# A change to a kernel

A Trainium2 kernel in Tile for eight cores. Each change is traced through the code before it is run; then its result is given, and at the end why.

## The inputs

From the reference program:

~~~python
kernel_name = 'mk_cond_resid_d2_seqx_r4_3406df'
~~~

The reference program's inputs, by name, type and shape, before any split over the cores:

~~~text
x: bfloat16 [8, 256, 512]
cond_2048: bfloat16 [8, 512]
L0_cond_W_emb: bfloat16 [512, 1024]
L0_cond_b_emb: bfloat16 [1024]
L0_cond_g_norm: bfloat16 [512]
L0_cond_W_qkv: bfloat16 [512, 1536]
L0_cond_g_q: bfloat16 [32]
L0_cond_g_k: bfloat16 [32]
L0_cond_W_out: bfloat16 [512, 512]
L1_cond_Wq: bfloat16 [16, 256, 16]
L1_cond_Wk: bfloat16 [16, 256, 16]
L1_cond_Wv: bfloat16 [16, 256, 16]
L1_cond_Wo: bfloat16 [256, 256]
~~~

## The kernel

This version passes the check below.

~~~python
from contextlib import ExitStack
from concourse import bass, mybir
from concourse.libnrt import (
    PhysicalAddress,
    get_dma_mask_from_physical,
    logical_to_physical_core_id,
)
BF = mybir.dt.bfloat16
F32 = mybir.dt.float32
ACT = mybir.ActivationFunctionType
OP = mybir.AluOpType
AX = mybir.AxisListType
ET = mybir.EngineType
CORES = 8
def input_shard_spec():
    b8 = ("core_a", "core_b", "hbm")
    return {"x": (b8, None, None), "L0_cond_W_emb": (None, b8), "L0_cond_b_emb": (b8,)}
def kernel(tc, ins, outs):
    nc = tc.nc
    out = outs[0]
    x, cond = ins["x"], ins["cond_2048"]
    with ExitStack() as st:
        P = st.enter_context(tc.sbuf_pool(name="sb", bufs=1))
        W = st.enter_context(tc.sbuf_pool(name="work", bufs=3))
        PS = st.enter_context(tc.psum_pool(name="ps", bufs=1))
        PQ = [tc.psum_pool(name=f"pq{i}", bufs=1, side=("left", "right")[i]) for i in range(2)]
        pqs = [p.__enter__() for p in PQ]
        PB = []
        def proj(c):
            return pqs[c // 2].tile([128, 512], F32, name=f"proj{c}", tag=f"proj{c}", bufs=1)
        def pair(dtype=F32):
            n = 512 if dtype == F32 else 1024
            return PS.tile([128, n], dtype, name="pair", tag="pair", bufs=2)
        def av(dtype=F32):
            return PS.tile([128, 512 if dtype == F32 else 1024], dtype, name="av", tag="av", bufs=1)
        def mix(dtype=F32):
            n = 512 if dtype == F32 else 1024
            return PS.tile([128, n], dtype, name="mix", tag="mix", bufs=1)
        every = P.tile([128, CORES, 1024], BF, name="every")
        osb = P.tile([128, 2, 2, 256], BF, name="osb")
        nc.scalar.preload_act_table_set("natural_log_exp_and_others")
        xs = P.tile([128, 2, 512], BF, name="xs")
        gn = P.tile([6, 128], BF, name="gn")
        cond8 = P.tile([8, 512], BF, name="cond8")
        brow = P.tile([1, 128], BF, name="brow")
        hrow = P.tile([1, 512], BF, name="hrow")
        wemb = P.tile([128, 4, 128], BF, name="wemb")
        wqkv = P.tile([128, 4, 1536], BF, name="wqkv")
        wout = P.tile([128, 4, 512], BF, name="wout")
        w1 = P.tile([128, 2, 64], BF, name="w1")
        wo = P.tile([16, 16, 256], BF, name="wo")
        hbc = P.tile([128, 512], BF, name="hbc")
        ident = P.tile([128, 128], BF, name="ident")
        warm = P.tile([128, 512], BF, name="warm")
        eps = P.tile([128, 1], F32, name="eps")
        hsel = P.tile([128, 4], BF, name="hsel")
        ident32 = P.tile([8, 8], F32, name="ident32")
        ones = P.tile([1, 128], BF, name="ones")
        fine1 = P.tile([128, 1], BF, name="fine1")
        ggfine = P.tile([128, 1], BF, name="ggfine")
        ggsq = P.tile([128, 1], F32, name="ggsq")
        hfine = P.tile([128, 1], F32, name="hfine")
        norm16 = P.tile([16, 512], BF, name="norm16")
        norms = P.tile([16, 2], F32, name="norms")
        small = P.tile([16, 1], BF, name="small")
        verdict = P.tile([1, 1], mybir.dt.int32, name="verdict")
        v = P.tile([128, 2, 16, 33], BF, name="v")
        v1 = P.tile([128, 4, 17], BF, name="v1")
        qa = P.tile([128, 512], BF, name="qa")
        ka = P.tile([128, 512], BF, name="ka")
        ssq = P.tile([128, 2], F32, name="ssq")
        rstd = P.tile([128, 2], F32, name="rstd")
        lns = P.tile([128, 2], F32, name="lns")
        xn = P.tile([128, 2, 512], BF, name="xn")
        xT = P.tile([128, 4, 256], BF, name="xT")
        xm = P.tile([128, 4, 256], BF, name="xm")
        cc = P.tile([128, 6], F32, name="cc")
        embT = P.tile([128, 4, 8], BF, name="embT")
        mine = P.tile([8, 128], F32, name="mine")
        modr = P.tile([8, 128], F32, name="modr")
        gg = P.tile([128, 1], F32, name="gg")
        mod = P.tile([128, 8], F32, name="mod")
        amul = P.tile([128, 4], F32, name="amul")
        nbm = P.tile([128, 1], F32, name="nbm")
        b = P.tile([128, 512], F32, name="b")
        hmax = P.tile([128, 1], F32, name="hmax")
        b1 = P.tile([128, 512], BF, name="b1")
        b2 = P.tile([128, 512], BF, name="b2")
        r1 = P.tile([128, 512], F32, name="r1")
        woe = P.tile([16, 256], BF, name="woe")
        acc = P.tile([16, 8, 256], F32, name="acc")
        wq = ins["L0_cond_W_qkv"][:, :].rearrange("(c p) n -> p c n", p=128)
        def load_qk(i, hf):
            s = slice(i * 512 + hf * 256, i * 512 + hf * 256 + 256)
            return nc.sync.dma_start(out=wqkv[:, :, s], in_=wq[:, :, s])
        qk = P.tile([128, 4, 512], BF, name="qk")
        o = P.tile([128, 4, 2, 128], BF, name="o")
        live = {}
        def project(c, halves=(0, 1), ks=(0, 1, 2, 3)):
            if ("pq", c) not in live:
                live["pq", c] = av() if c == 3 else proj(c)
            pq = live["pq", c]
            for i in halves:
                for k in ks:
                    nc.tensor.matmul(pq[:, i * 256:(i + 1) * 256],
                                     wqkv[:, k, i * 512 + c * 128:i * 512 + (c + 1) * 128], xm[:, k, :],
                                     start=(k == 0), stop=(k == 3))
        def evacuate(c):
            raw = live["raw", c] = W.tile([128, 512], F32, name="raw", bufs=4)
            nc.vector.tensor_copy(raw[:], live["pq", c][:])
        def square(c):
            sq = live["sq", c] = W.tile([128, 512], BF, name="sq")
            if c >= 2:
                nc.gpsimd.tensor_tensor(sq[:], live["raw", c][:], live["raw", c][:], OP.mult)
            else:
                nc.scalar.activation(sq[:], live["raw" if c else "pq", c][:], ACT.Square)
        def stats(*cs):
            n = len(cs)
            pss = proj(3) if cs[0] < 2 else av()
            for i, c in enumerate(cs):
                for t in range(4):
                    d = i * 16 + t * 4
                    nc.tensor.matmul(pss[:, d:d + 4], live["sq", c][:, t * 128:(t + 1) * 128], hsel[:], start=True, stop=True)
            rs = W.tile([128, 16 * n], F32, name=f"rs{n}")
            nc.scalar.activation(rs[:], pss[:, 0:16 * n], ACT.Ln, bias=eps[:])
            live["rs", cs[0]] = cs, rs
        def rsqrt(c0):
            cs, rs = live["rs", c0]
            n = len(cs)
            rb = W.tile([128, n, 4, 4, 1], BF, name=f"rb{n}")
            nc.scalar.activation(rb[:].rearrange("p c t h o -> p (c t h o)"), rs[:], ACT.Exp, scale=-0.5)
            for i, c in enumerate(cs):
                live["hl", c] = (rb[:, i],)
        def spread(c):
            pr = live["pr", c] = pair()
            for t in range(4):
                for n, part in enumerate(live["hl", c]):
                    for h in range(4):
                        nc.tensor.matmul(pr[32 * h:32 * h + 32, t * 128:(t + 1) * 128],
                                         part[:, t, h, :].broadcast_to([128, 32]), ident[:],
                                         start=True, stop=True)
        def normalize(c):
            raw, pr = live["raw", c], live["pr", c]
            nc.vector.scalar_tensor_tensor(qk[:, c, 0:256], raw[:, 0:256], gg[:], pr[:, 0:256], OP.mult, OP.mult)
            nc.vector.tensor_tensor(qk[:, c, 256:512], raw[:, 256:512], pr[:, 256:512], OP.mult)
        def values(t, ks):
            if ks[0] == 0:
                live["pv", t] = pair() if t else mix()
            pv = live["pv", t]
            for k in ks:
                nc.tensor.matmul(pv[:], xm[:, k, t * 128:(t + 1) * 128], wqkv[:, k, 1024:1536],
                                 start=(k == 0), stop=(k == 3))
        def keep_values(t):
            nc.vector.tensor_copy(v[:, t, :, 0:32], live["pv", t][:].rearrange("p (h d) -> p h d", d=32))
        def scores(c, p, at, pre=()):
            S = big(at)
            Sv = S[:].rearrange("p (i j q) -> p i j q", i=2, j=2)
            for j in range(2):
                for i in range(2):
                    r = 2 * p + i
                    rr = slice(32 * r, 32 * r + 32)
                    nc.tensor.matmul(Sv[:, i, j, :], qk[rr, c, 256 + j * 128:256 + (j + 1) * 128], qk[rr, c, 0:256],
                                     start=True, stop=True)
            for c0 in pre:
                stats(c0)
            E = W.tile([128, 2, 2, 256], BF, name="E", bufs=7)
            nc.scalar.activation(E[:].rearrange("p i j q -> p (i j q)"), S[:], ACT.Exp, scale=32.0 ** -0.5)
            live["E", c, p] = E
        def weigh(c, p):
            E = live["E", c, p]
            if c == 3:
                live["o", c, p] = av() if p else pair()
            elif p == 0:
                live["o", c, 0] = live["o", c, 1] = pair() if c == 1 else av()
            pov = live["o", c, p][:, 0:264].rearrange("p (t h d) -> p t h d", t=2, h=4)
            for i in range(2):
                r = 2 * p + i
                for t in range(2):
                    for j in range(2):
                        nc.tensor.matmul(pov[:, t, r, :], E[:, i, j, t * 128:(t + 1) * 128], v[:, j, 4 * c + r, :],
                                         start=(j == 0), stop=(j == 1))
        def mean(c, lo, hi):
            n = hi - lo
            pov = live["o", c, lo // 2][:, 0:264].rearrange("p (t h d) -> p t h d", t=2, h=4)
            rz = W.tile([128, 2, n, 1], F32, name=f"rz{n}")
            nc.vector.reciprocal(rz[:], pov[:, :, lo:hi, 32:33])
            nc.vector.tensor_tensor(o[:, c, :, 32 * lo:32 * hi].rearrange("p t (h d) -> p t h d", h=n), pov[:, :, lo:hi, 0:32],
                                    rz[:].broadcast_to([128, 2, n, 32]), OP.mult)
        OG = P.tile([128, 4, 320], BF, name="OG")
        def turn_mm(c):
            pt = live["pt", c] = mix()
            for t in range(2):
                nc.tensor.matmul(pt[:, t * 128:(t + 1) * 128], o[:, c, t, :], ident[:], start=True, stop=True)
            if c < 3:
                for t in range(2):
                    nc.tensor.matmul(pt[:, 256:320], o[:, c, t, :], w1[:, t, :], start=(t == 0), stop=(t == 1))
        def turn_out(c):
            n = 320 if c < 3 else 256
            (nc.scalar.copy if c else nc.vector.tensor_copy)(OG[:, c, 0:n], live["pt", c][:, 0:n])
        def turn(c):
            turn_mm(c)
            turn_out(c)
        def compress(c):
            pg = pair()
            for t in range(2):
                nc.tensor.matmul(pg[:, 0:64], o[:, c, t, :], w1[:, t, :], start=(t == 0), stop=(t == 1))
            nc.vector.tensor_copy(OG[:, c, 256:320], pg[:, 0:64])
        def out_start(*halves):
            if 0 in halves:
                live["y"] = [pair(), pair()]
            for h in halves:
                nc.tensor.matmul(live["y"][h][:], ident[:], xs[:, :, h * 256:h * 256 + 256], start=True, stop=False)
        def out_project(c, halves=(0, 1)):
            for h in halves:
                for t in range(2):
                    nc.tensor.matmul(live["y"][h][:, t * 256:(t + 1) * 256], OG[:, c, t * 128:(t + 1) * 128],
                                     wout[:, c, h * 256:h * 256 + 256], start=False, stop=False)
        with tc.manual_schedule(engines={ET.PE, ET.Activation, ET.DVE, ET.Pool, ET.SP}):
            nc.sync.dma_start(out=xs[:, 0, :], in_=x[0, 0:128, :])
            nc.scalar.dma_start(out=xs[:, 1, :], in_=x[0, 128:256, :])
            nc.sync.dma_start(out=cond8[:], in_=cond[:, :])
            nc.scalar.dma_start(out=brow[:], in_=ins["L0_cond_b_emb"][:].rearrange("(o n) -> o n", o=1))
            nc.sync.dma_start(out=wemb[:], in_=ins["L0_cond_W_emb"][:, :].rearrange("(p k) n -> p k n", k=4))
            nc.scalar.dma_start(out=gn[0:4, :], in_=ins["L0_cond_g_norm"][:].rearrange("(c p) -> c p", p=128))
            for i in range(2):
                load_qk(i, 0)
            for i, n in enumerate(("L0_cond_g_q", "L0_cond_g_k")):
                nc.gpsimd.dma_start(out=gn[4 + i:5 + i, :].rearrange("o (r d) -> o r d", d=32),
                                    in_=ins[n][:].rearrange("(o r d) -> o r d", o=1, r=1).broadcast_to([1, 4, 32]))
            nc.gpsimd.memset(ident[:], 0.0)
            nc.gpsimd.affine_select(out=ident[:], in_=ident[:], compare_op=OP.not_equal, fill=1.0,
                                    base=0, pattern=[[-1, 128]], channel_multiplier=1)
            nc.gpsimd.memset(w1[:], 0.0)
            me = nc.gpsimd.partition_id()
            nc.gpsimd.dma_start(out=hrow[:], in_=cond[bass.ds(me, 1), :])
            nc.vector.memset(warm[:], 0.0)
            nc.vector.memset(ones[:], 1.0)
            nc.vector.memset(fine1[:], 1.0)
            nc.vector.memset(eps[:], 1e-6)
            nc.vector.memset(hsel[:], 0.0)
            for r in range(4):
                nc.vector.memset(hsel[32 * r:32 * r + 32, r:r + 1], 1.0 / 32)
            nc.vector.memset(v[:, :, :, 32:33], 1.0)
            nc.vector.memset(v1[:, :, 16:17], 1.0)
            nc.vector.memset(qa[:], 1.0)
            nc.vector.memset(ka[:], 0.0)
            nc.vector.tensor_copy(ident32[:], ident[0:8, 0:8])
            pw = proj(0)
            def keep(n, cols=512):
                for _ in range(n):
                    nc.tensor.matmul(pw[:, 0:cols], warm[:, 0:128], warm[:, 0:cols], start=True, stop=True)
            keep(5)
            keep(1, 256)
            junk = [W.tile([128, 512], BF, name=f"junk{t}") for t in range(2)]
            nc.scalar.activation(junk[0][:], xs[:, 0, :], ACT.Square, accum_out=ssq[:, 0:1])
            nc.scalar.activation(junk[1][:], xs[:, 1, :], ACT.Square, accum_out=ssq[:, 1:2])
            pc = mix(BF)
            for k in range(4):
                nc.tensor.transpose(pc[:, k * 8:(k + 1) * 8], cond8[:, k::4], ident[0:8, 0:8])
            nc.vector.tensor_copy(embT[:].rearrange("p k b -> p (k b)"), pc[:, 0:32])
            keep(1, 256)
            nc.scalar.activation(lns[:], ssq[:], ACT.Ln, scale=1.0 / 512, bias=eps[:])
            nc.scalar.activation(rstd[:], lns[:], ACT.Exp, scale=-0.5)
            for t in range(2):
                nc.vector.tensor_scalar(xn[:, t, :], xs[:, t, :], rstd[:, t:t + 1], None, OP.mult)
            pm = av()
            nc.tensor.matmul(pm[0:8, 0:128], ones[:, 0:8], brow[:], start=True, stop=False)
            for k in range(4):
                nc.tensor.matmul(pm[0:8, 0:128], embT[:, k, :], wemb[:, k, :], start=False, stop=(k == 3))
            nc.scalar.copy(mine[:], pm[0:8, 0:128])
            with tc.collective(replica_groups=[list(range(CORES))], shared_outs=[modr[:]], sems=1) as ca:
                inc = ca.remote_dma_broadcast_einops(modr[:], mine[:], remote_sem=ca.sems[0], rearrange="R S n -> S R n")
                sent = ca.last_trigger
                ca.wait_inc(ca.sems[0], inc, acquire=[modr[:]])
            lv = load_qk(0, 1)
            tc.add_manual_dep(lv.ins, sent.ins.name,
                              mybir.DependencyInfo(mybir.DependencyClass.Sync, mybir.DependencyReason.DATA),
                              reason="the exchange goes first")
            load_qk(1, 1)
            nc.sync.dma_start(out=wqkv[:, :, 1024:1536], in_=wq[:, :, 1024:1536])
            for i, n in enumerate("qkv"):
                at = (0, 32, 48)[i]
                nc.sync.dma_start(out=w1[:, :, at:at + 16], in_=ins["L1_cond_W" + n][1, :, :].rearrange("(c p) n -> p c n", p=128))
            nc.sync.dma_start(out=wout[:], in_=ins["L0_cond_W_out"][:, :].rearrange("(c p) n -> p c n", p=128))
            nc.sync.dma_start(out=wo[:], in_=ins["L1_cond_Wo"][:, :].rearrange("(g d) n -> d g n", d=16))
            keep(1)
            pn = mix(BF)
            nc.tensor.transpose(pn[:, 0:6], gn[:], ident[0:6, 0:6])
            keep(1, 256)
            pts = []
            for h in range(2):
                pt = pair(BF)
                pts.append(pt)
                for i in range(2):
                    c = 2 * h + i
                    for t in range(2):
                        nc.tensor.transpose(pt[:, i * 256 + t * 128:i * 256 + (t + 1) * 128], xn[:, t, c * 128:(c + 1) * 128], ident[:])
            nc.vector.tensor_copy(cc[:], pn[:, 0:6])
            nc.vector.tensor_tensor(gg[:], cc[:, 4:5], cc[:, 5:6], OP.mult)
            nc.vector.tensor_copy(xT[:, 0:2, :].rearrange("p c q -> p (c q)"), pts[0][:, 0:512])
            nc.scalar.copy(xT[:, 2:4, :].rearrange("p c q -> p (c q)"), pts[1][:, 0:512])
            pm = av()
            nc.tensor.matmul(pm[:, 0:8], modr[:], ident32[:], start=True, stop=True)
            nc.vector.tensor_copy(mod[:], pm[:, 0:8])
            nc.vector.scalar_tensor_tensor(amul[:], pm[:, 0:4], 1.0, cc[:, 0:4], OP.add, OP.mult)
            ph = pair()
            nc.tensor.matmul(ph[:], ones[:], hrow[:], start=True, stop=True)
            for c in range(4):
                if c == 2:
                    nc.scalar.activation(xm[:, c, :], xT[:, c, :], ACT.Identity, scale=amul[:, c:c + 1], bias=mod[:, 4 + c:5 + c])
                else:
                    nc.vector.tensor_scalar(xm[:, c, :], xT[:, c, :], amul[:, c:c + 1], mod[:, 4 + c:5 + c], OP.mult, OP.add)
            nc.scalar.copy(hbc[:], ph[:])
            def open_big():
                i = len(PB)
                PQ[i].__exit__(None, None, None)
                ctx = tc.psum_pool(name=f"pb{i}", bufs=1, side=("left", "right")[i], reuse_waits="tile")
                PB.append(st.enter_context(ctx) if i else (ctx, ctx.__enter__()))
            def big(i):
                return (PB[1] if i else PB[0][1]).tile([128, 1024], F32, name=f"big{i}", tag=f"big{i}", bufs=1)
            project(0)
            square(0)
            evacuate(0)
            project(1)
            evacuate(1)
            stats(0)
            rsqrt(0)
            square(1)
            nc.gpsimd.tensor_scalar(b[:], hbc[:], 1.0, 1e30, OP.subtract, OP.mult)
            nc.gpsimd.tensor_copy(ka[32:33, :], b[32:33, :])
            nc.gpsimd.tensor_copy(b1[64:128, :], b[64:128, :])
            nc.gpsimd.tensor_tensor(ka[64:65, :], b[64:65, :], b1[64:65, :], OP.subtract)
            project(2, (0,))
            project(2, (1,), (0, 1))
            spread(0)
            normalize(0)
            project(2, (1,), (2, 3))
            evacuate(2)
            square(2)
            project(3, (0,))
            stats(1)
            rsqrt(1)
            project(3, (1,), (0, 1))
            open_big()
            scores(0, 0, 0)
            project(3, (1,), (2, 3))
            evacuate(3)
            square(3)
            nc.gpsimd.tensor_tensor(r1[96:97, :], b[96:97, :], b1[96:97, :], OP.subtract)
            for c in range(4):
                at = slice(c * 128, (c + 1) * 128)
                nc.gpsimd.tensor_tensor(wout[:, c, at], wout[:, c, at], ident[:], OP.add)
            nc.gpsimd.tensor_copy(b2[96:97, :], r1[96:97, :])
            nc.gpsimd.tensor_tensor(ka[96:97, :], r1[96:97, :], b2[96:97, :], OP.subtract)
            nc.gpsimd.tensor_tensor(acc[:], wo[:, 0:8, :], wo[:, 8:16, :], OP.add)
            nc.gpsimd.tensor_tensor(acc[:, 0:4], acc[:, 0:4], acc[:, 4:8], OP.add)
            nc.gpsimd.tensor_tensor(acc[:, 0:2], acc[:, 0:2], acc[:, 2:4], OP.add)
            nc.gpsimd.tensor_tensor(woe[:], acc[:, 0], acc[:, 1], OP.add)
            spread(1)
            normalize(1)
            nc.vector.tensor_reduce(hmax[:], hbc[:], AX.X, OP.max)
            open_big()
            scores(0, 1, 1)
            values(0, (0, 1))
            stats(2)
            rsqrt(2)
            values(0, (2,))
            scores(1, 0, 0)
            values(0, (3,))
            keep_values(0)
            scores(1, 1, 1, pre=(3,))
            rsqrt(3)
            spread(2)
            normalize(2)
            values(1, (0, 1, 2, 3))
            keep_values(1)
            scores(2, 0, 0)
            spread(3)
            normalize(3)
            scores(2, 1, 1)
            weigh(0, 0)
            weigh(0, 1)
            mean(0, 0, 4)
            nc.vector.tensor_scalar(nbm[:], hmax[:], 1.0, -1e30, OP.subtract, OP.mult)
            nc.vector.tensor_tensor(ggsq[:], gg[:], gg[:], OP.mult)
            nc.vector.tensor_scalar(hfine[:], nbm[:], 0.0, None, OP.not_equal)
            nc.vector.scalar_tensor_tensor(ggfine[:], ggsq[:], 144.0, hfine[:], OP.is_lt, OP.mult)
            weigh(1, 0)
            weigh(1, 1)
            scores(3, 0, 0)
            mean(1, 0, 4)
            turn(0)
            weigh(2, 0)
            scores(3, 1, 1)
            weigh(2, 1)
            mean(2, 0, 4)
            PB[0][0].__exit__(None, None, None)
            PC = st.enter_context(tc.psum_pool(name="pc", bufs=1, reuse_waits="tile"))
            SA, SB = (PC.tile([128, 512], F32, name=n, tag=n, bufs=1) for n in ("sa", "sb"))
            S1 = big(1)
            banks = [(SA[:, 0:256], SB[:, 0:256]), (S1[:, 0:256], S1[:, 512:768])]
            def p1_add(halves, lhs, rhs, start, stop):
                for h in halves:
                    for i in range(2):
                        at = 64 * h + 32 * i
                        m = 32 if i else 16
                        nc.tensor.matmul(banks[h][i][at:at + m, :], lhs[:, 32 * i:32 * i + m], rhs[:, h * 256:h * 256 + 256],
                                         start=start, stop=stop)
            for t in range(2):
                p1_add((0,), w1[:, t, :], xs[:, t, :], t == 0, False)
            turn(1)
            weigh(3, 0)
            mean(3, 0, 2)
            p1_add((0,), OG[:, 0, 256:320], wout[:, 0, :], False, False)
            weigh(3, 1)
            mean(3, 2, 4)
            turn(2)
            for t in range(2):
                p1_add((1,), w1[:, t, :], xs[:, t, :], t == 0, False)
            p1_add((1,), OG[:, 0, 256:320], wout[:, 0, :], False, False)
            p1_add((0, 1), OG[:, 1, 256:320], wout[:, 1, :], False, False)
            compress(3)
            for c in (2, 3):
                p1_add((0, 1), OG[:, c, 256:320], wout[:, c, :], False, c == 3)
            def put_q(h):
                nc.scalar.activation(qa[0:16, h * 256:h * 256 + 256], banks[h][0][64 * h:64 * h + 16, :], ACT.Copy, scale=0.25)
            def put_k(h):
                nc.vector.tensor_tensor(ka[0:16, h * 256:h * 256 + 256], banks[h][1][64 * h + 32:64 * h + 48, :],
                                        hbc[0:16, h * 256:h * 256 + 256], OP.mult)
            E1 = [P.tile([128, 4, 256], BF, name=f"E1_{h}") for h in range(2)]
            hn = [P.tile([128, 2, 16], BF, name=f"hn{h}") for h in range(2)]
            hT = [P.tile([16, 256], BF, name=f"hT{h}") for h in range(2)]
            rz1 = [P.tile([128, 2, 1], F32, name=f"rz1_{h}") for h in range(2)]
            def scores1(h, S, ks):
                n = len(ks)
                for i, k in enumerate(ks):
                    nc.tensor.matmul(S[:, i * 256:(i + 1) * 256], ka[0:97, k * 128:(k + 1) * 128],
                                     qa[0:97, h * 256:h * 256 + 256], start=True, stop=True)
                nc.scalar.activation(E1[h][:, ks[0]:ks[0] + n, :].rearrange("p k q -> p (k q)"), S[:, 0:n * 256], ACT.Exp, bias=nbm[:])
            def norm(i, t):
                nc.vector.scalar_tensor_tensor(norm16[:], t[0:16, :], 1.0, t[0:16, :], OP.mult, OP.mult,
                                               accum_out=norms[:, i:i + 1])
            def weigh_norms():
                nc.vector.tensor_scalar(small[:], norms[:, 0:1], 1e18, None, OP.is_lt)
                nc.vector.scalar_tensor_tensor(small[:], norms[:, 1:2], 1e18, small[:], OP.is_lt, OP.mult)
            def judge():
                pf = SA
                nc.tensor.matmul(pf[0:1, 0:1], small[:], fine1[0:16, :], start=True, stop=False)
                nc.tensor.matmul(pf[0:1, 0:1], ggfine[:], fine1[:], start=False, stop=True)
                nc.vector.tensor_copy(verdict[:], pf[0:1, 0:1])
            def weigh1(h):
                po1 = av()
                po1v = po1[:, 0:34].rearrange("p (a d) -> p a d", d=17)
                for a in range(2):
                    for k in range(4):
                        nc.tensor.matmul(po1v[:, a, :], E1[h][:, k, a * 128:(a + 1) * 128], v1[:, k, :],
                                         start=(k == 0), stop=(k == 3))
                nc.vector.reciprocal(rz1[h][:], po1v[:, :, 16:17])
                nc.vector.tensor_tensor(hn[h][:], po1v[:, :, 0:16], rz1[h][:].broadcast_to([128, 2, 16]), OP.mult)
            def turn1(h, then=None):
                pht = mix(BF)
                for a in range(2):
                    nc.tensor.transpose(pht[0:16, a * 128:(a + 1) * 128], hn[h][:, a, :], ident[:])
                if then:
                    then()
                nc.vector.tensor_tensor(hT[h][:], pht[0:16, 0:256], hbc[0:16, h * 256:h * 256 + 256], OP.mult)
            def finish1(h):
                for e in range(2):
                    nc.tensor.matmul(live["y"][h][:, e * 256:(e + 1) * 256], woe[:, e * 128:(e + 1) * 128], hT[h][:],
                                     start=False, stop=(e == 1))
                (nc.vector.tensor_copy if h else nc.scalar.copy)(osb[:, h].rearrange("p c s -> p (c s)"), live["y"][h][:])
            vT = P.tile([64, 512], BF, name="vT")
            def put_v(h):
                (nc.vector.tensor_copy if h else nc.scalar.copy)(vT[32:64, h * 256:h * 256 + 256],
                                                                 banks[h][1][64 * h + 32:64 * h + 64, :])
            def turn_v():
                pv = av(BF)
                for a in range(4):
                    nc.tensor.transpose(pv[:, a * 32:(a + 1) * 32], vT[32:64, a * 128:(a + 1) * 128], ident[32:64, 32:64])
                nc.vector.tensor_copy(v1[:, :, 0:16], pv[:, 0:128].rearrange("p (a d) -> p a d", d=32)[:, :, 16:32])
            put_q(0)
            put_k(0)
            put_q(1)
            put_v(0)
            put_k(1)
            put_v(1)
            turn_mm(3)
            scores1(0, SA, (0, 1))
            out_start(0)
            scores1(0, SB, (2, 3))
            turn_out(3)
            norm(0, ka)
            out_project(0, (0,))
            turn_v()
            norm(1, qa)
            weigh_norms()
            out_project(1, (0,))
            out_project(2, (0,))
            weigh1(0)
            scores1(1, S1, (0, 1, 2, 3))
            turn1(0, judge)
            out_project(3, (0,))
            finish1(0)
            weigh1(1)
            out_start(1)
            out_project(0, (1,))
            turn1(1)
            for c in (1, 2, 3):
                out_project(c, (1,))
            finish1(1)
            good = nc.values_load(verdict[:], engines=[ET.PE, ET.Activation, ET.DVE, ET.Pool, ET.SP])
        with tc.If(good != 144, preferred_fallthrough_block=False):
            for c in range(4):
                for r in range(4):
                    rr = slice(32 * r, 32 * r + 32)
                    for t in range(2):
                        sp = mix()
                        nc.tensor.matmul(sp[:, 0:256], qk[rr, c, t * 128:(t + 1) * 128], qk[rr, c, 256:512], start=True, stop=True)
                        nm = W.tile([128, 1], F32, name="nm")
                        nc.vector.tensor_reduce(nm[:], sp[:, 0:256], AX.X, OP.max)
                        nc.vector.tensor_scalar(nm[:], nm[:], -(32.0 ** -0.5), None, OP.mult)
                        e0 = W.tile([128, 256], BF, name="e0")
                        nc.scalar.activation(e0[:], sp[:, 0:256], ACT.Exp, scale=32.0 ** -0.5, bias=nm[:])
                        pe = av()
                        for j in range(2):
                            nc.tensor.matmul(pe[:, j * 128:(j + 1) * 128], e0[:, j * 128:(j + 1) * 128], ident[:], start=True, stop=True)
                        eT = W.tile([128, 256], BF, name="eT")
                        nc.vector.tensor_copy(eT[:], pe[:, 0:256])
                        po = mix()
                        for j in range(2):
                            nc.tensor.matmul(po[:, 0:33], eT[:, j * 128:(j + 1) * 128], v[:, j, 4 * c + r, :], start=(j == 0), stop=(j == 1))
                        rz = W.tile([128, 1], F32, name="rzs")
                        nc.vector.reciprocal(rz[:], po[:, 32:33])
                        nc.vector.tensor_scalar(o[:, c, t, rr], po[:, 0:32], rz[:], None, OP.mult)
                pt = mix()
                for t in range(2):
                    nc.tensor.matmul(pt[:, t * 128:(t + 1) * 128], o[:, c, t, :], ident[:], start=True, stop=True)
                nc.vector.tensor_copy(OG[:, c, 0:256], pt[:, 0:256])
            y0f = P.tile([128, 2, 512], F32, name="y0f")
            y0 = P.tile([128, 2, 512], BF, name="y0")
            for t in range(2):
                py = pair()
                nc.tensor.matmul(py[:], ident[:], xs[:, t, :], start=True, stop=False)
                for c in range(4):
                    nc.tensor.matmul(py[:], OG[:, c, t * 128:(t + 1) * 128], wout[:, c, :], start=False, stop=(c == 3))
                nc.vector.tensor_copy(y0f[:, t, :], py[:])
                nc.scalar.copy(y0[:, t, :], py[:])
            pq1 = mix()
            for t in range(2):
                nc.tensor.matmul(pq1[0:48, :], w1[:, t, 0:48], y0[:, t, :], start=(t == 0), stop=(t == 1))
            nc.scalar.activation(qa[0:16, :], pq1[0:16, :], ACT.Copy, scale=0.25)
            nc.vector.tensor_tensor(ka[0:16, :], pq1[32:48, :], hbc[0:16, :], OP.mult)
            pv1 = av()
            for a in range(4):
                for t in range(2):
                    nc.tensor.matmul(pv1[:, a * 16:(a + 1) * 16], y0[:, t, a * 128:(a + 1) * 128], w1[:, t, 48:64],
                                     start=(t == 0), stop=(t == 1))
            nc.vector.tensor_copy(v1[:, :, 0:16], pv1[:, 0:64].rearrange("p (a d) -> p a d", d=16))
            hT1 = P.tile([16, 512], BF, name="hT1")
            for a in range(4):
                aa = slice(a * 128, (a + 1) * 128)
                sp = mix()
                nc.tensor.matmul(sp[:], qa[0:97, aa], ka[0:97, :], start=True, stop=True)
                nm = W.tile([128, 1], F32, name="nm")
                nc.vector.tensor_reduce(nm[:], sp[:], AX.X, OP.max, negate=True)
                e1 = W.tile([128, 512], BF, name="e1")
                nc.scalar.activation(e1[:], sp[:], ACT.Exp, bias=nm[:])
                pe = av()
                for k in range(4):
                    nc.tensor.matmul(pe[:, k * 128:(k + 1) * 128], e1[:, k * 128:(k + 1) * 128], ident[:], start=True, stop=True)
                eT1 = W.tile([128, 512], BF, name="eT1")
                nc.vector.tensor_copy(eT1[:], pe[:])
                po = mix()
                for k in range(4):
                    nc.tensor.matmul(po[:, 0:17], eT1[:, k * 128:(k + 1) * 128], v1[:, k, :], start=(k == 0), stop=(k == 3))
                rz = W.tile([128, 1], F32, name="rzs")
                nc.vector.reciprocal(rz[:], po[:, 16:17])
                hs = W.tile([128, 16], BF, name="hs")
                nc.vector.tensor_scalar(hs[:], po[:, 0:16], rz[:], None, OP.mult)
                pt = mix(BF)
                nc.tensor.transpose(pt[0:16, 0:128], hs[:], ident[:])
                nc.vector.tensor_tensor(hT1[:, aa], pt[0:16, 0:128], hbc[0:16, aa], OP.mult)
            for e in range(2):
                po = pair()
                nc.tensor.matmul(po[:], woe[:, e * 128:(e + 1) * 128], hT1[:], start=True, stop=True)
                l1 = W.tile([128, 512], F32, name="l1")
                nc.vector.tensor_copy(l1[:], po[:])
                nc.gpsimd.tensor_tensor(osb[:, :, e, :], l1[:].rearrange("p (h s) -> p h s", h=2),
                                        y0f[:, e, :].rearrange("p (h s) -> p h s", h=2), OP.add)
        ov = out[:, :, :].rearrange("r (c p) (h s) -> p h r c s", p=128, h=2)
        ev = every[:].rearrange("p r (h c s) -> p h r c s", h=2, c=2)
        with tc.collective(replica_groups=[list(range(CORES))], shared_outs=[every[:]], sems=14) as cc_:
            for arm in tc.SwitchCoreId([ET.Pool, ET.SP, ET.Activation], n=512):
                rank = arm.logical % CORES
                root = logical_to_physical_core_id(arm.logical - rank, arm.node_id_4, trn_type="TRN2")
                if rank == 0:
                    cc_.wait_entry_barrier(synchronizes=[every[:]])
                    nc.sync.dma_start(out=ov[:, 0, 0], in_=osb[:, 0])
                    for h in range(2):
                        if h == 1:
                            nc.sync.dma_start(out=ov[:, 1, 0], in_=osb[:, 1])
                        for r in range(1, CORES):
                            src = logical_to_physical_core_id(arm.logical + r, arm.node_id_4, trn_type="TRN2")
                            lanes = bin(get_dma_mask_from_physical(src, root)).count("1")
                            cc_.wait_inc(cc_.sems[h * 7 + r - 1], lanes, acquire=[every[:, r, h * 512:(h + 1) * 512]])
                            eng = nc.scalar if r % 2 else nc.sync
                            eng.dma_start(out=ov[:, h, r], in_=ev[:, h, r])
                else:
                    pa = PhysicalAddress.from_phys(root, node_id=arm.node_id_4)
                    m = get_dma_mask_from_physical(arm.pa.phys, root)
                    for h in range(2):
                        cc_.remote_dma(every[:, rank, h * 512:(h + 1) * 512], osb[:, h].rearrange("p c s -> p (c s)"),
                                       remote_sem=cc_.sems[h * 7 + rank - 1],
                                       pid=pa.pnc, routing_id=pa.rid, dma_engine_mask=m)
~~~

## The check

Each version is built for the chip and then run in the instruction-level simulator with its race detector on. The run must end, and the outputs must be finite and agree with the reference within bounds. A version can fail by a data race, a semaphore race, a deadlock, NaN or inf, wrong values, a read of memory that it has not written, or a refusal by the build. The simulator fills memory that was never written with NaN and refuses most reads of bytes that still belong to an earlier tile. Tile gives a tile its slot at its first write; tiles of one tag take their slots in the order in which the code first writes them, while other ready work may be reordered; a deadlock over slots is found when the kernel is built.

## Change 1, to the kernel above

~~~diff
--- before.py
+++ after.py
@@ -48,7 +48,8 @@
         wqkv = P.tile([128, 4, 1536], BF, name="wqkv")
         wout = P.tile([128, 4, 512], BF, name="wout")
         w1 = P.tile([128, 2, 64], BF, name="w1")
-        wo = P.tile([16, 16, 256], BF, name="wo")
+        wo = P.tile([128, 2, 256], BF, name="wo")
+        sel = P.tile([128, 16], BF, name="sel")
         hbc = P.tile([128, 512], BF, name="hbc")
         ident = P.tile([128, 128], BF, name="ident")
         warm = P.tile([128, 512], BF, name="warm")
@@ -60,9 +61,10 @@
         ggfine = P.tile([128, 1], BF, name="ggfine")
         ggsq = P.tile([128, 1], F32, name="ggsq")
         hfine = P.tile([128, 1], F32, name="hfine")
-        norm16 = P.tile([16, 512], BF, name="norm16")
-        norms = P.tile([16, 2], F32, name="norms")
-        small = P.tile([16, 1], BF, name="small")
+        rows = P.tile([128, 128], BF, name="rows")
+        squares = P.tile([128, 128], F32, name="squares")
+        norms = P.tile([128, 1], F32, name="norms")
+        small = P.tile([128, 1], BF, name="small")
         verdict = P.tile([1, 1], mybir.dt.int32, name="verdict")
         v = P.tile([128, 2, 16, 33], BF, name="v")
         v1 = P.tile([128, 4, 17], BF, name="v1")
@@ -88,7 +90,6 @@
         b2 = P.tile([128, 512], BF, name="b2")
         r1 = P.tile([128, 512], F32, name="r1")
         woe = P.tile([16, 256], BF, name="woe")
-        acc = P.tile([16, 8, 256], F32, name="acc")
         wq = ins["L0_cond_W_qkv"][:, :].rearrange("(c p) n -> p c n", p=128)
         def load_qk(i, hf):
             s = slice(i * 512 + hf * 256, i * 512 + hf * 256 + 256)
@@ -196,7 +197,7 @@
                     nc.tensor.matmul(pt[:, 256:320], o[:, c, t, :], w1[:, t, :], start=(t == 0), stop=(t == 1))
         def turn_out(c):
             n = 320 if c < 3 else 256
-            (nc.scalar.copy if c else nc.vector.tensor_copy)(OG[:, c, 0:n], live["pt", c][:, 0:n])
+            (nc.scalar.copy if c in (1, 2) else nc.vector.tensor_copy)(OG[:, c, 0:n], live["pt", c][:, 0:n])
         def turn(c):
             turn_mm(c)
             turn_out(c)
@@ -245,6 +246,7 @@
             nc.vector.memset(qa[:], 1.0)
             nc.vector.memset(ka[:], 0.0)
             nc.vector.tensor_copy(ident32[:], ident[0:8, 0:8])
+            nc.vector.tensor_reduce(sel[:], ident[:].rearrange("p (g d) -> p d g", d=16), AX.X, OP.max)
             pw = proj(0)
             def keep(n, cols=512):
                 for _ in range(n):
@@ -282,7 +284,7 @@
                 at = (0, 32, 48)[i]
                 nc.sync.dma_start(out=w1[:, :, at:at + 16], in_=ins["L1_cond_W" + n][1, :, :].rearrange("(c p) n -> p c n", p=128))
             nc.sync.dma_start(out=wout[:], in_=ins["L0_cond_W_out"][:, :].rearrange("(c p) n -> p c n", p=128))
-            nc.sync.dma_start(out=wo[:], in_=ins["L1_cond_Wo"][:, :].rearrange("(g d) n -> d g n", d=16))
+            nc.sync.dma_start(out=wo[:], in_=ins["L1_cond_Wo"][:, :].rearrange("(t p) n -> p t n", p=128))
             keep(1)
             pn = mix(BF)
             nc.tensor.transpose(pn[:, 0:6], gn[:], ident[0:6, 0:6])
@@ -352,10 +354,6 @@
                 nc.gpsimd.tensor_tensor(wout[:, c, at], wout[:, c, at], ident[:], OP.add)
             nc.gpsimd.tensor_copy(b2[96:97, :], r1[96:97, :])
             nc.gpsimd.tensor_tensor(ka[96:97, :], r1[96:97, :], b2[96:97, :], OP.subtract)
-            nc.gpsimd.tensor_tensor(acc[:], wo[:, 0:8, :], wo[:, 8:16, :], OP.add)
-            nc.gpsimd.tensor_tensor(acc[:, 0:4], acc[:, 0:4], acc[:, 4:8], OP.add)
-            nc.gpsimd.tensor_tensor(acc[:, 0:2], acc[:, 0:2], acc[:, 2:4], OP.add)
-            nc.gpsimd.tensor_tensor(woe[:], acc[:, 0], acc[:, 1], OP.add)
             spread(1)
             normalize(1)
             nc.vector.tensor_reduce(hmax[:], hbc[:], AX.X, OP.max)
@@ -411,16 +409,15 @@
             turn(1)
             weigh(3, 0)
             mean(3, 0, 2)
-            p1_add((0,), OG[:, 0, 256:320], wout[:, 0, :], False, False)
             weigh(3, 1)
             mean(3, 2, 4)
             turn(2)
+            p1_add((0,), OG[:, 0, 256:320], wout[:, 0, :], False, False)
             for t in range(2):
                 p1_add((1,), w1[:, t, :], xs[:, t, :], t == 0, False)
+            compress(3)
             p1_add((1,), OG[:, 0, 256:320], wout[:, 0, :], False, False)
-            p1_add((0, 1), OG[:, 1, 256:320], wout[:, 1, :], False, False)
-            compress(3)
-            for c in (2, 3):
+            for c in (1, 2, 3):
                 p1_add((0, 1), OG[:, c, 256:320], wout[:, c, :], False, c == 3)
             def put_q(h):
                 nc.scalar.activation(qa[0:16, h * 256:h * 256 + 256], banks[h][0][64 * h:64 * h + 16, :], ACT.Copy, scale=0.25)
@@ -437,17 +434,8 @@
                     nc.tensor.matmul(S[:, i * 256:(i + 1) * 256], ka[0:97, k * 128:(k + 1) * 128],
                                      qa[0:97, h * 256:h * 256 + 256], start=True, stop=True)
                 nc.scalar.activation(E1[h][:, ks[0]:ks[0] + n, :].rearrange("p k q -> p (k q)"), S[:, 0:n * 256], ACT.Exp, bias=nbm[:])
-            def norm(i, t):
-                nc.vector.scalar_tensor_tensor(norm16[:], t[0:16, :], 1.0, t[0:16, :], OP.mult, OP.mult,
-                                               accum_out=norms[:, i:i + 1])
-            def weigh_norms():
-                nc.vector.tensor_scalar(small[:], norms[:, 0:1], 1e18, None, OP.is_lt)
-                nc.vector.scalar_tensor_tensor(small[:], norms[:, 1:2], 1e18, small[:], OP.is_lt, OP.mult)
             def judge():
-                pf = SA
-                nc.tensor.matmul(pf[0:1, 0:1], small[:], fine1[0:16, :], start=True, stop=False)
-                nc.tensor.matmul(pf[0:1, 0:1], ggfine[:], fine1[:], start=False, stop=True)
-                nc.vector.tensor_copy(verdict[:], pf[0:1, 0:1])
+                nc.tensor.matmul(SA[0:1, 0:1], small[:], fine1[:], start=True, stop=True)
             def weigh1(h):
                 po1 = av()
                 po1v = po1[:, 0:34].rearrange("p (a d) -> p a d", d=17)
@@ -457,12 +445,10 @@
                                          start=(k == 0), stop=(k == 3))
                 nc.vector.reciprocal(rz1[h][:], po1v[:, :, 16:17])
                 nc.vector.tensor_tensor(hn[h][:], po1v[:, :, 0:16], rz1[h][:].broadcast_to([128, 2, 16]), OP.mult)
-            def turn1(h, then=None):
+            def turn1(h):
                 pht = mix(BF)
                 for a in range(2):
                     nc.tensor.transpose(pht[0:16, a * 128:(a + 1) * 128], hn[h][:, a, :], ident[:])
-                if then:
-                    then()
                 nc.vector.tensor_tensor(hT[h][:], pht[0:16, 0:256], hbc[0:16, h * 256:h * 256 + 256], OP.mult)
             def finish1(h):
                 for e in range(2):
@@ -474,10 +460,20 @@
                 (nc.vector.tensor_copy if h else nc.scalar.copy)(vT[32:64, h * 256:h * 256 + 256],
                                                                  banks[h][1][64 * h + 32:64 * h + 64, :])
             def turn_v():
-                pv = av(BF)
+                pv = live["tv"] = av(BF)
                 for a in range(4):
-                    nc.tensor.transpose(pv[:, a * 32:(a + 1) * 32], vT[32:64, a * 128:(a + 1) * 128], ident[32:64, 32:64])
+                    aa = slice(a * 128, (a + 1) * 128)
+                    nc.tensor.transpose(pv[:, a * 32:(a + 1) * 32], vT[32:64, aa], ident[32:64, 32:64])
+                    for i, t in enumerate((qa, ka)):
+                        nc.tensor.transpose(pv[:, 128 + a * 32 + i * 16:144 + a * 32 + i * 16], t[0:16, aa], ident[0:16, 0:16])
                 nc.vector.tensor_copy(v1[:, :, 0:16], pv[:, 0:128].rearrange("p (a d) -> p a d", d=32)[:, :, 16:32])
+                nc.vector.tensor_copy(rows[:], pv[:, 128:256])
+                nc.vector.scalar_tensor_tensor(squares[:], rows[:], 1.0, rows[:], OP.mult, OP.mult, accum_out=norms[:])
+                nc.vector.scalar_tensor_tensor(small[:], norms[:], 1e18, ggfine[:], OP.is_lt, OP.mult)
+            def fold_heads():
+                for t in range(2):
+                    nc.tensor.matmul(live["y"][1][0:16, 0:256], sel[:], wo[:, t, :], start=(t == 0), stop=(t == 1))
+                nc.vector.tensor_copy(woe[:], live["y"][1][0:16, 0:256])
             put_q(0)
             put_k(0)
             put_q(1)
@@ -489,16 +485,16 @@
             out_start(0)
             scores1(0, SB, (2, 3))
             turn_out(3)
-            norm(0, ka)
+            turn_v()
+            scores1(1, S1, (0, 1, 2, 3))
+            fold_heads()
             out_project(0, (0,))
-            turn_v()
-            norm(1, qa)
-            weigh_norms()
-            out_project(1, (0,))
-            out_project(2, (0,))
             weigh1(0)
-            scores1(1, S1, (0, 1, 2, 3))
-            turn1(0, judge)
+            for c in (1, 2):
+                out_project(c, (0,))
+            judge()
+            nc.vector.tensor_copy(verdict[:], SA[0:1, 0:1])
+            turn1(0)
             out_project(3, (0,))
             finish1(0)
             weigh1(1)
@@ -509,7 +505,7 @@
                 out_project(c, (1,))
             finish1(1)
             good = nc.values_load(verdict[:], engines=[ET.PE, ET.Activation, ET.DVE, ET.Pool, ET.SP])
-        with tc.If(good != 144, preferred_fallthrough_block=False):
+        with tc.If(good != 128, preferred_fallthrough_block=False):
             for c in range(4):
                 for r in range(4):
                     rr = slice(32 * r, 32 * r + 32)
~~~

### Trace

1. Hunks in order.
   - `wo` becomes [128,2,256] and `sel` [128,16] is added.
   - `norm16` and the [16,·] `norms` and `small` give way to `rows`, `squares`, `norms` [128,1] and `small` [128,1]. `acc` is removed.
   - `turn_out`: c=3 moves from ScalarE to VectorE.
   - `sel` is built by a `tensor_reduce` over `ident`. The `wo` DMA gets a new layout. The four Pool adds are removed.
   - The `p1_add` calls and `compress(3)` are reordered (tag `pair`; banks SA, SB, S1).
   - `norm` and `weigh_norms` are removed. `judge` is one matmul into SA. `turn1` loses its callback.
   - `turn_v` adds eight transposes into its `av(BF)` bank, plus three VectorE ops.
   - `fold_heads` writes `live["y"][1]`.
   - The tail is reordered, and the constant goes from 144 to 128.

2. Head fold. `sel[p,d]` is the max over g of `ident[p,16g+d]`, which is 1 exactly when p mod 16 = d. Examples: p=0 gives d=0, p=17 gives d=1, p=127 gives d=15. `wo[p,t,n]` is row 128t+p. `sel.T @ wo[:,t,:]`, summed over t=0,1, gives row d the 16 rows with index ≡ d mod 16. The old adds summed `g` under `(g d)`, the same rows. The sum is fp32 and is rounded once into `woe`, so values hold. `ident` is complete before the reduce, since Pool writes it earlier and the tile dependency orders the read.

3. Does `fold_heads` damage `y`? `live["y"] = [pair(), pair()]` is set in `out_start(0)`, which precedes it. Before y[0] and y[1], the `pair` users are `live["o",3,0]` and `pg`. Their readers `mean(3,0,2)` and the `OG[:,3,256:320]` copy come earlier on VectorE. y[1] gets its slot at the fold, and no other `pair` tile is written afterwards in the fast path. The fold group ends with `stop=(t == 1)`, the `woe` copy reads it, and `out_start(1)` with `start=True` writes all 512 columns later, held by the write-after-read dependency on the tile. y[0] sits in another bank. Closed.

4. `p1_add` order. SA and SB each carry one group for h=0: start with xs, then OG 0, 1, 2, 3. S1's two banks do the same for h=1. `OG[:,3,256:320]` is written by `compress(3)`, which follows `mean(3,2,4)`. The last c=3 matmul still has stop. All use K=128, so every matmul spans all rows. Nothing is lost by the reorder.

5. Verdict arithmetic. `rows[p,:]` has 4·32 = 128 columns: token a·128+p, 16 q values and 16 k values. `norms[p]` is their squared sum. `small` = (norms<1e18)·ggfine, with `ggfine` 0 or 1 on each of 128 partitions. `judge` sums 128 entries, giving 128 in the good case; the old count was 16+128=144. `!= 128` agrees. `ggfine` is written after `mean(0,...)`, well before. SA is overwritten only after the `Exp` read of `scores1(0, SA)`.

6. Could the new order deadlock? PE runs SA scores, `out_start(0)`, SB scores, `turn_v`, S1 scores, fold, `out_project(0)`, `weigh1(0)`. `weigh1(0)` needs the only `av` slot, which is freed by VectorE's `v1` and `rows` copies. Those need the transposes, already issued ahead of it on PE. `scores1(1, S1)` overwrites S1 after `put_q(1)`, `put_k(1)` and `put_v(1)`. `turn1(0)` needs `mix`, released by `turn_out(3)` on VectorE before `turn_v`'s copies. No cycle appears.

7. Bytes in `turn_v`. `pv` is [128,1024] bf16, 2 KiB, one bank. vT transposes fill columns 0:32, 32:64, 64:96, 96:128. The new ones fill `128+a*32+i*16` to `144+...`: a=0 gives 128:144 and 144:160; a=2 gives 192:208 and 208:224; a=3 gives 224:240 and 240:256. They are disjoint, all even in length and on 4-byte boundaries, so each 2-byte pair lands in its own word. The clearing of `has_written` bits by each transpose does no harm, because nothing accumulates there. All source rows 0:16 of `qa` and `ka` have been written by `put_q` and `put_k`.

8. Which array rows feed that bank? `vT[32:64, aa]` with `ident[32:64, 32:64]` has K=32 starting at partition 32: row tile 32. `t[0:16, aa]` with `ident[0:16, 0:16]` has K=16 starting at partition 0: row tile 0. Both write 128 output partitions, all four quadrants. PE order is:
   - a=0: vT (row 32) to 0:32; qa (row 0) to 128:144; ka (row 0) to 144:160
   - a=1: vT (row 32) to 32:64; qa (row 0); and so on
   - a=3: vT to 96:128; then qa, ka

   That makes seven changes between row tiles in one bank, with no instruction of another engine between them.

9. Is anything ordering those writes? All eight new inputs and vT are ready once `put_v(1)` ends, so a wait may precede the first use of a source but none waits on the previous transpose. The Trainium skill's page on PSUM says different row tiles cannot access one PSUM bank at the same time, software must synchronise them, and two such TensorE writes raise a collision; disjoint columns do not help. Its TensorE page says matmuls on different row groups run concurrently, starting about 4 ns apart. In-order issue and completion therefore do not keep them apart. Tile adds only queue order between two TensorE instructions, which is not enough across row tiles.

10. Does the unchanged code already contain this pattern? In `scores`, i selects row tile 2p+i and `Sv[:, i, j, :]` selects columns 512i, so each row tile has its own bank. The old `turn_v` used only rows 32:64. The embedding `pm` mixes K=1 with K=128, where the full-height matmul includes the small tile's rows, so the two are not disjoint row tiles. The fallback's `qk[rr,...]` matmuls write one `mix` tile each, with a VectorE read between. The interleave in `turn_v` is the first case of disjoint row tiles sharing a bank with nothing ordering them.

11. Remaining operands. `squares` takes both inputs from `rows` at partition 0, and `norms` and `ggfine` start there too, so no quadrant mismatch arises. VectorE reads bf16 PSUM legally. Space shrinks: `acc` (8 KiB) is gone and `wo` drops from 8 KiB to 1 KiB. The `sel` reduction is a max, so bf16 output loses nothing.

12. Weighing. Values, slots, space and waits all hold. One fault remains: the interleaved transposes from row tiles 32 and 0 into the single `av` bank, unordered and adjacent on PE in every run. The forecast is a PSUM bank conflict reported at `turn_v`. The residual doubt is whether the detector models row tiles for transposes this short.

Verdict before the run: it fails with a data race (chance of passing: 22 in 100).

### Result

The version failed with a data race.

~~~text
concourse.bass_interp.WorkerRaceCondition: Worker process crashed during simulation: 1 (exit code 1), 2 (exit code 1), 3 (exit code 1), 4 (exit code 1), 5 (exit code 1), 6 (exit code 1), 7 (exit code 1), 8 (exit code 1)
Worker 1 raised bass_rust.PsumBankConflict: PSUM bank conflict (core 0): PE WRITE(av_693) and the earlier PE WRITE(av_693) both use PSUM bank 1, partitions 0-31, and nothing orders them: the earlier instruction is PE instruction #581 and engine PE is only synchronized with PE instructions through #565. PSUM collision: two Tensor Engine matmuls from different row tiles (stationary operands at SBUF partitions 32 and 0, tiling mode 32x128) write the same PSUM bank quadrant (partitions 0-127 and 0-127) without ordering. The PE array runs different row tiles of one tiling mode concurrently; on trn2 [cut]
Prior Instruction I-694 :  PE Matmult out=[dt.bfloat16@av_693_set:[[1024, 128], [1, 32]]] in=[dt.bfloat16@ident_124_set+4128:[[128, 32], [1, 32]], dt.bfloat16@vT_673_set+16384:[[512, 32], [1, 128]]] start_tensor_calc=True stop_tensor_calc=True is_transpose=True tile_size=(32, 128) tile_position=(32, 0) ldweights=False  layer=timed_kernel
Current Instruction I-695 :  PE Matmult out=[dt.bfloat16@av_693_set+128:[[1024, 128], [1, 16]]] in=[dt.bfloat16@ident_124_set:[[128, 16], [1, 16]], dt.bfloat16@qa_141_set:[[512, 16], [1, 128]]] start_tensor_calc=True stop_tensor_calc=True is_transpose=True tile_size=(32, 128) tile_position=(0, 0) ldweights=False  layer=timed_kernel
Prior Instruction Traceback:
File "kernel.py", line 488, in kernel
turn_v()
File "kernel.py", line 466, in turn_v
nc.tensor.transpose(pv[:, a * 32:(a + 1) * 32], vT[32:64, aa], ident[32:64, 32:64])
~~~

## Trying a fix

Steps 8 and 9 found this fault: I-694 reads vT and ident at partition 32, I-695 reads qa and ident at partition 0, and both write av_693 in bank 1, unordered. The row-0 transposes need another bank; `mix` is free once `turn_out(3)` has read it.

~~~diff
--- before.py
+++ after.py
@@ -461,12 +461,13 @@
                                                                  banks[h][1][64 * h + 32:64 * h + 64, :])
             def turn_v():
-                pv = live["tv"] = av(BF)
+                pv = av(BF)
+                pn = mix(BF)
                 for a in range(4):
                     aa = slice(a * 128, (a + 1) * 128)
                     nc.tensor.transpose(pv[:, a * 32:(a + 1) * 32], vT[32:64, aa], ident[32:64, 32:64])
                     for i, t in enumerate((qa, ka)):
-                        nc.tensor.transpose(pv[:, 128 + a * 32 + i * 16:144 + a * 32 + i * 16], t[0:16, aa], ident[0:16, 0:16])
+                        nc.tensor.transpose(pn[:, a * 32 + i * 16:a * 32 + i * 16 + 16], t[0:16, aa], ident[0:16, 0:16])
                 nc.vector.tensor_copy(v1[:, :, 0:16], pv[:, 0:128].rearrange("p (a d) -> p a d", d=32)[:, :, 16:32])
-                nc.vector.tensor_copy(rows[:], pv[:, 128:256])
+                nc.vector.tensor_copy(rows[:], pn[:, 0:128])
                 nc.vector.scalar_tensor_tensor(squares[:], rows[:], 1.0, rows[:], OP.mult, OP.mult, accum_out=norms[:])
                 nc.vector.scalar_tensor_tensor(small[:], norms[:], 1e18, ggfine[:], OP.is_lt, OP.mult)
~~~

Only row tile 32 writes the `av` bank now, and only row tile 0 writes the `mix` bank. The new `mix` tile waits for `turn_out(3)`, which VectorE runs before the copies in `turn_v`; `turn1(0)` then waits for the `rows` copy, issued earlier. No bank is added and no wait cycle appears. A second fault behind the first, in the head fold or the verdict, remains the smaller risk. Chance of passing: 88 in 100.

The patched version passed the check.

The pass confirms the cause and the patch cures it: the two row tiles now write different banks. The patched version was not run on a chip. The forecast's "Only row tile 32 writes the `av` bank now" holds inside `turn_v` alone: `weigh1` also writes this bank, at K=128. Given up: the new transposes wait for `turn_out(3)`. The wait of `turn1(0)` for the `rows` copy adds no order, since `turn1(0)` reads `hn`, which VectorE writes after that copy.

## Why change 1 failed

The rule that decides is in the message and in the Trainium skill's PSUM page: different row tiles of one tiling mode may not write one bank × quadrant together, and software must order them.

Before change 1, `turn_v` had only row-32 transposes, so queue order was enough.

A chip is at risk too: that page records collision errors at four or more fp32 columns per matmul and silently wrong sums at one or two.

The trace in hindsight. The forecast was right, by the real cause. Steps 8 and 9 decided it.

Step 9 is false in "All eight new inputs and vT are ready once `put_v(1)` ends". `put_v(1)` runs on VectorE, while `put_q(1)` and `put_v(0)` run on ScalarE, so its end says nothing of them. The finding stands, since a wait for these sources, all written before the transposes, does not order two transposes.

The doubt in step 12, whether the detector models row tiles for such short transposes, is settled: it stopped at the first pair. The slot order of step 6 fits the patched version's pass. The pass does not test the count of step 5: a wrong count would only send the kernel into the body of `tc.If`, which computes `osb` again.

To carry over. When a change adds matmuls or transposes to an existing PSUM tile, compare the row tiles of their stationary operands, by start partition and height, with those already writing that bank. Different row tiles of one tiling mode on a shared bank and quadrant need real ordering or separate banks, even with disjoint columns.
